# A change to a kernel

A Trainium2 kernel in raw Bass. Each change is traced through the code before it is run; then its result is given, and at the end why.

## The inputs

From the reference program:

~~~python
kernel_name = 'mk_metaformer_d1_conv_nhwc512_r4_652646'
~~~

The reference program's inputs, by name, type and shape:

~~~text
x: float32 [1, 32, 128, 128]
L0_conv_z2: float32 [1, 32, 128, 128]
L0_conv_z3: float32 [1, 32, 128, 128]
L0_conv_ln1_w: float32 [32]
L0_conv_ln1_b: float32 [32]
L0_conv_ln2_w: float32 [32]
L0_conv_ln2_b: float32 [32]
L0_conv_ln3_w: float32 [32]
L0_conv_ln3_b: float32 [32]
L0_conv_ln5_w: float32 [32]
L0_conv_ln5_b: float32 [32]
L0_conv_l1_w: float32 [32, 32]
L0_conv_l1_b: float32 [32]
L0_conv_l2_w: float32 [32, 32]
L0_conv_l2_b: float32 [32]
L0_conv_l3_w: float32 [32, 32]
L0_conv_l3_b: float32 [32]
L0_conv_l4_w: float32 [32, 32]
L0_conv_l4_b: float32 [32]
L0_conv_l5_w: float32 [32, 32]
L0_conv_l5_b: float32 [32]
L0_conv_g1_w: float32 [32, 32]
L0_conv_g1_b: float32 [32]
L0_conv_g2_w: float32 [32, 32]
L0_conv_g2_b: float32 [32]
L0_conv_g3_w: float32 [32, 32]
L0_conv_g3_b: float32 [32]
L0_conv_g4_w: float32 [32, 32]
L0_conv_g4_b: float32 [32]
L0_conv_g5_w: float32 [32, 32]
L0_conv_g5_b: float32 [32]
L0_ffn_W_g: float32 [128, 8]
L0_ffn_w1: float32 [8, 128, 512]
L0_ffn_b1: float32 [8, 512]
L0_ffn_w2: float32 [8, 512, 128]
L0_ffn_b2: float32 [8, 128]
~~~

## The kernel

This version passes the check below. Parts that the changes do not touch are left out, as marked.

~~~python
from contextlib import ExitStack
import concourse.bass as bass
from concourse import mybir
ALU = mybir.AluOpType
ACT = mybir.ActivationFunctionType
F32 = mybir.dt.float32
BF16 = mybir.dt.bfloat16
I32 = mybir.dt.int32
AX = mybir.AxisListType
P = 128
C = 32
Q = P // C
CH = P // Q
NCH = 4
SLOTS = 10
# ... lines 16 to 24 left out
EPS_C, EPS = 1e-6, 1e-5
def build(nc, x, z2, z3, conv_w, conv_b, ln_p, W_g, w1, b1, w2, b2, out):
    with ExitStack() as ctx:
        def sb(name, shape, dt=F32):
            return ctx.enter_context(nc.sbuf_tensor(name, shape, dt))
        def sem(name):
            return ctx.enter_context(nc.semaphore(name))
        bank = [ctx.enter_context(nc.psum_tensor(f"bank{i}", [P, 512], F32)) for i in range(8)]
        X = sb("X", [P, C, P])
        Z23 = sb("Z23", [P, 2, C, P])
        Z2, Z3 = Z23[:, 0], Z23[:, 1]
        ZA = sb("ZA", [P, C, P])
        ZB = sb("ZB", [P, C, P])
        ZD = sb("ZD", [P, P, C])
        p2T = sb("p2T", [P, C, P])
        p3T = sb("p3T", [P, C, P])
        z12, z13 = Z2, Z3
        R = sb("R", [P, SLOTS, Q, C])
        RS = sb("RS", [P, SLOTS, Q, C])
        lnp = sb("lnp", [P, 4, 2])
        lnb = sb("lnb", [P, 4, 96])
        braw = sb("braw", [96, SLOTS, C])
        ZDf = ZD[:].rearrange("p a b -> p (a b)")
        bsum = ZDf[0:96, 0:SLOTS * P].rearrange("p (s q c) -> p s q c", s=SLOTS, q=Q)
        bhi = ZDf[0:96, 2048:2048 + SLOTS * C * 2].bitcast(BF16)
        bmid = ZDf[0:96, 3072:3072 + SLOTS * C * 2].bitcast(BF16)
        BB = sb("BB", [96, SLOTS * P], BF16)
        pick3 = sb("pick3", [96, P], BF16)
        ident = sb("ident", [P, P])
        blk = sb("blk", [P, P])
        cen = sb("cen", [P, P])
        mhalf = sb("mhalf", [P, C])
        sq = sb("sq", [P, 2, 512])
        sd = sb("sd", [P, 2, 512])
        rn = sb("rn", [P, 2, 512])
        sg = sb("sg", [P, 2, 256])
        epsc = sb("epsc", [P, 1])
        bn = sb("bn", [P, C, 6])
        st = sb("st", [P, 8, C])
# ... lines 64 to 75 stand in the diff
        b1T = sb("b1T", [P, E_ * K_])
        b2s = sb("b2s", [P, E_ * P])
        XL = ZB
        XT = p2T
        BH = p3T[:].rearrange("p a b -> p (a b)").bitcast(BF16).rearrange("p (n b) -> p n b", b=P)
        AW = sb("AW", [P, TOP * C, 2, TILES], BF16)
        wg = sb("wg", [P, E_])
        ZAf = ZA[:].rearrange("p a b -> p (a b)")
# ... lines 84 to 114 left out
        Y1, Y2 = p2T, p3T
# ... lines 116 to 120 left out
        s = {n: sem(n) for n in (
            "w_in xr_out tbn tst trs xln txl txlc lgt rt_ rex wk rank vmm ve idx_set te_set cst b1_in b1_turned b1_set "
            "ftx fxc fw1 fm1 fad fge fm2 fy fsi fgi pool_go fin").split()}
# ... lines 124 to 134 stand in the diff
        def rsqrt(act, out, v, ready, count, done, before):
            act.preload_act_table_set("natural_log_exp_and_others")
            act.wait_ge(s[ready], count)
            act.activation(out, v, ACT.Ln).then_inc(s[done], 1)
            act.wait_ge(s[done], before + 1)
            act.activation(out, out, ACT.Exp, scale=-0.5).then_inc(s[done], 1)
        def elu_exp(act, n):
            act.wait_ge(s["um5"], n + 1)
            if n >= 2:
                act.wait_ge(s["y5"], n - 1)
            act.activation(ue[:, n % 2, :], um[:, n % 2, :], ACT.Exp).then_inc(s["ue5"], 1)
        def elu_add(dve, n):
# ... lines 147 to 155 stand in the diff
            dve.tensor_tensor(st[:, 1, :], me, mo, ALU.subtract).then_inc(s[tag], 1)
            dve.tensor_tensor(st[:, 3, :], ve, vo, ALU.add).then_inc(s[tag], 1)
            dve.wait_ge(s[tag], base + 3)
            dve.tensor_scalar(st[:, 2, :], st[:, 0, :], 0.5, None, ALU.mult)
            dve.scalar_tensor_tensor(st[:, 4, :], st[:, 1, :], 0.25, st[:, 1, :], ALU.mult, ALU.mult)\
                .then_inc(s[tag], 1)
            dve.tensor_scalar(st[:, 7, :], st[:, 3, :], 1.0 / P, eps, ALU.mult, ALU.add).then_inc(s[tag], 1)
            dve.wait_ge(s[tag], base + 5)
            dve.tensor_tensor(st[:, 5, :], st[:, 7, :], st[:, 4, :], ALU.add).then_inc(s[tag], 1)
# ... lines 165 to 168 left out
        def load_experts(eng, r, quad):
            _, vals = nc.values_load_multi_w_load_instructions(
                tile_e[0:1, bass.ds(BODY * r + 4 * quad, 4)], engines=(eng.engine,), min_val=0, max_val=E_ - 1,
                skip_runtime_bounds_check_because="the table's entries are a count of 0 to 8, cut at 7")
            for n, v in enumerate(vals):
                expert_of[4 * quad + n] = v
        def tiles(eng, experts, *stages):
            def body(r, first):
                for n in range(first, BODY):
# ... lines 178 to 181 left out
                    for stage, ahead in stages:
                        if not isinstance(r, int) or 0 <= BODY * r + n + ahead < TILES:
                            stage(r, n + ahead)
# ... lines 185 to 190 left out
        def logits(pe, n):
            pe.wait_ge(s["txlc"], n + 1)
            for c in range(4 * n, 4 * n + 4):
                mm = pe.matmul(bank[6][:, c * E_:(c + 1) * E_], XT[:, c, :], wg[:], start=True, stop=True)
# ... lines 195 to 211 stand in the diff
            sp.wait_ge(s["ein"], 8)
            sp.dma_start(w1s.rearrange("p (e f) -> p e f", e=E_), w1.rearrange("e h f -> h e f")).then_inc(s["w_in"], 16)
            sp.dma_start(w2s.rearrange("p (e k h) -> p e k h", e=E_, h=P), w2.rearrange("e (k p) h -> p e k h", p=P))\
                .then_inc(s["w_in"], 16)
            xr = xrows.ap().rearrange("(c i) j -> i c j", i=P)
            for n in range(4):
                sp.wait_ge(s["xln"], 8 * n + 8)
                sp.dma_start(xr[:, 8 * n:8 * n + 8, :], XL[:, 8 * n:8 * n + 8, :]).then_inc(s["xr_out"], 16)
            for u in range(RING):
                sp.wait_ge(sct[u], 16 * (TILES // RING))
            yr = yrows.ap()[0:TOP * C * P, :].rearrange("(k c i) j -> k i c j", k=TOP, i=P)
            for n in range(4):
                for k, Y in enumerate((Y1, Y2)):
                    sp.dma_start(Y[:, 8 * n:8 * n + 8, :], yr[k][:, 8 * n:8 * n + 8, :]).then_inc(y_in[n], 16)
            for n in range(4):
                sp.wait_ge(s["fin"], 16 * (n + 1))
                sp.dma_start(out_v[:, 8 * n:8 * n + 8, :], X[:, 8 * n:8 * n + 8, :]).then_inc(s["out_done"], 16)
            sp.wait_ge(s["out_done"], 64)
        @block.gpsimd
        def _(pool):
            pool.memset(R[:], 0.0).then_inc(s["r_zero"], 1)
            pool.memset(ident[:], 0.0).then_inc(s["ones_set"], 1)
            pool.wait_ge(s["ones_set"], 1)
            pool.affine_select(out=ident[:], in_=ident[:], compare_op=ALU.not_equal, fill=1.0, base=0,
# ... lines 236 to 243 left out
            pool.iota(spare[:], pattern=[[P, TILES]], base=(TOP * C + 1) * P, channel_multiplier=1, **imp)\
                .then_inc(s["cst"], 1)
# ... lines 246 to 251 stand in the diff
                pool.sem_inc(s["pool_go"], 1)
                pool.indirect_dma_start(out=xg[:, n % RING, :], out_offset=None, in_=xrows.ap(),
# ... lines 254 to 263 left out
            tiles(pool, False, (gather, 5), (scatter, 0))
        @block.tensor
# ... lines 266 to 297 stand in the diff
                    o = bank[4 + m % 4][:, 256 * h:256 * h + 256]
                    pe.matmul(o, z[:, 2 * m + h, :], RS[:, a:a + 2].rearrange("p s q c -> p (s q c)"),
# ... lines 300 to 325 stand in the diff
            pe.wait_ge(s["t1c"], 7)
            pe.transpose(bank[0][:, 0:E_ * K_], b1r[:], ident[0:E_ * K_, 0:E_ * K_]).then_inc(s["b1_turned"], 1)
            for n in range(C):
# ... lines 329 to 333 left out
                pe.matmul(bank[4 + n % 4][:, :], ZB[:, n, :], RS[:, 0:4].rearrange("p s q c -> p (s q c)"),
                          start=True, stop=False)
                pe.matmul(bank[4 + n % 4][:, :], pick3[:], BB[:, 0:512], start=False, stop=True)\
                    .then_inc(s["pra"], 1)
                g = n // 4
# ... lines 339 to 346 stand in the diff
                if n % 4 == 3:
                    mm.then_inc(s["g5mm"], 1)
            pe.wait_ge(s["gata"], C)
            for n in range(8):
                pe.wait_ge(s["tzc"] if n >= 2 else s["b1_set"], n - 1 if n >= 2 else 1)
                for v in range(4):
                    mm = pe.transpose(bank[n % 2][:, v * P:(v + 1) * P], z13[:, 4 * n + v, :], ident[:])
                mm.then_inc(s["tz"], 1)
            pe.wait_ge(s["tzc"], 8)
            for n in range(8):
                if n >= 4:
                    pe.wait_ge(s["einc"], n - 3)
                d = slice(64 * (n // 4), 64 * (n // 4) + 64)
                for v in range(8):
                    c = 8 * (n % 4) + v
                    o = bank[4 + n % 4][:, v * 64:(v + 1) * 64]
                    pe.matmul(o, p2T[:, c, :], z12[:, c, d], start=True, stop=False)
# ... lines 364 to 389 stand in the diff
                    pe.wait_ge(s["txlc"], n - 1)
                for v in range(4):
                    mm = pe.transpose(bank[4 + n % 2][:, v * P:(v + 1) * P], XL[:, 4 * n + v, :], ident[:])
# ... lines 393 to 399 left out
            pe.wait_ge(s["mh_set"], 14)
# ... lines 401 to 408 left out
            def x_turn(r, n):
                pe.wait_ge(g_in[n % RING], 16 * (BODY // RING * r + n // RING + 1))
                past(pe, s["fxc"], r, n - 1)
                pe.transpose(bank[n % 2][:, 0:P], xg[:, n % RING, :], ident[:]).then_inc(s["ftx"], 1)
# ... lines 413 to 426 left out
                                   w2s[:, bass.ds(e * F + k * P, P)], start=(k == 0), stop=(k == K_ - 1))
                mm.then_inc(s["fm2"], 1)
# ... lines 429 to 453 stand in the diff
                    act.wait_ge(s["gate" + tag], m - 1)
                elif before:
                    act.wait_ge(s["gate2"], 15 + m)
# ... lines 457 to 481 stand in the diff
            act.activation(b1T[:], bank[0][:, 0:E_ * K_], ACT.Copy).then_inc(s["b1_set"], 1)
            for n in range(C):
# ... lines 484 to 491 left out
                if n % 4 == 3:
                    g = n // 4
                    act.wait_ge(s["g5mm"], g + 1)
                    act.activation(sig5[:, 16 * g:16 * g + 16, :].rearrange("p j c -> p (j c)"),
                                   bank[2 + g % 2][:, :], ACT.Sigmoid).then_inc(s["g5s"], 1)
            for n in range(8):
                act.wait_ge(s["tz"], n + 1)
                act.activation(ZD[:].rearrange("p a b -> p (a b)")[:, 512 * n:512 * n + 512], bank[n % 2][:, :],
# ... lines 500 to 527 stand in the diff
                act.activation(XT[:, 4 * n:4 * n + 4, :].rearrange("p a b -> p (a b)"), bank[4 + n % 2][:, :],
                               ACT.Copy).then_inc(s["txlc"], 1)
            act.wait_ge(s["rt_"], 2)
            act.activation(rt[:, 1, :], rt[:, 0, :], ACT.Exp).then_inc(s["rex"], 1)
# ... lines 532 to 543 left out
        def _(dve):
            dve.memset(mhalf[:], -0.5).then_inc(s["mh_set"], 1)
            dve.memset(pick3[:], 0.0).then_inc(s["mh_set"], 1)
            dve.memset(epsc[:], EPS).then_inc(s["mh_set"], 1)
            dve.memset(BB[:], 0.0).then_inc(s["mh_set"], 1)
            dve.memset(ones[:], 1.0).then_inc(s["mh_set"], 1)
            dve.memset(zero256[:], 0.0).then_inc(s["mh_set"], 1)
            dve.memset(blk[:], 0.0).then_inc(s["mh_set"], 1)
            dve.wait_ge(s["mh_set"], 7)
            for k in range(3):
                dve.memset(pick3[32 * k:32 * k + 1, :], 1.0).then_inc(s["mh_set"], 1)
            for q in range(Q):
                d = slice(q * C, (q + 1) * C)
                dve.memset(blk[d, d], 1.0 / C).then_inc(s["mh_set"], 1)
            dve.wait_ge(s["ones_set"], 2)
            dve.wait_ge(s["mh_set"], 10 + Q)
            dve.tensor_tensor(cen[:], ident[:], blk[:], ALU.subtract).then_inc(s["consts"], 1)
            dve.wait_ge(s["lnp_in"], 64)
            for g in range(4):
                dve.tensor_copy(lnb[:, g, :], lnp[:, g, 1:2].to_broadcast([P, 96])).then_inc(s["lnb_set"], 1)
            dve.wait_ge(s["diag_in"], 64)
# ... lines 565 to 593 stand in the diff
                    ins = dve.tensor_tensor(
                        dst[:].rearrange("p c (q i) -> p i q c", q=Q)[:, 2 * m + h],
# ... lines 596 to 652 stand in the diff
                    ins = dve.tensor_tensor(
                        Z23[:, h, :, 4 * n:4 * n + 4].rearrange("p c j -> p j c"),
# ... lines 655 to 682 stand in the diff
            dve.wait_ge(s["tbn"], C)
            row_stats(dve, EPS, "tst", 0)
            dve.wait_ge(s["trs"], 2)
            for c in range(C):
                dve.tensor_scalar(XL[:, c, :], X[:, c, :], st[:, 2, c:c + 1], st[:, 6, c:c + 1],
                                  ALU.subtract, ALU.mult).then_inc(s["xln"], 1)
# ... lines 689 to 695 left out
            def over_e(v):
                return v.unsqueeze(2).to_broadcast([P, C, E_])
            def over_c(v):
                return v.unsqueeze(1).to_broadcast([P, C, E_])
# ... lines 700 to 702 left out
            step(dve.tensor_reduce(rs_[:, 0, :], L, AX.X, ALU.max))
            step(dve.tensor_tensor(ce(0), L, over_e(rs_[:, 0, :]), ALU.subtract))
            dve.wait_ge(s["rex"], 1)
            step(dve.tensor_reduce(rs_[:, 1, :], ce(1), AX.X, ALU.add))
            step(dve.reciprocal(rs_[:, 2, :], rs_[:, 1, :]))
            step(dve.tensor_tensor(ce(2), ce(1), over_e(rs_[:, 2, :]), ALU.mult))
            for k in range(TOP):
                src, hot = ce(2 + k), ce(4 + k)
                step(dve.tensor_reduce(prob[:, k, :], src, AX.X, ALU.max))
                step(dve.tensor_tensor(ce(6), src, over_e(prob[:, k, :]), ALU.is_equal))
                step(dve.tensor_tensor(ce(6), ce(6), over_c(w8[:]), ALU.mult))
                step(dve.tensor_reduce(rs_[:, 3, :], ce(6), AX.X, ALU.max))
                step(dve.tensor_tensor(hot, over_c(w8[:]), over_e(rs_[:, 3, :]), ALU.is_equal))
                if k + 1 < TOP:
                    step(dve.scalar_tensor_tensor(ce(3), hot, -2.0, src, ALU.mult, ALU.add))
            dve.tensor_tensor(M_[:], rt[:, 4, :], rt[:, 5, :], ALU.add).then_inc(s["wk"], 1)
# ... lines 719 to 721 left out
            step(dve.tensor_tensor_scan(rt[:, 7, :], rt[:, 6, :], zero256[:], 0.0, ALU.add, ALU.add))
            step(dve.tensor_tensor(rt[:, 8, :], rt[:, 7, :], rt[:, 6, :], ALU.subtract))
            step(dve.tensor_tensor(re_[:, 0, :], ec[7][:, :, C - 1], ec[8][:, :, 0], ALU.subtract))
            step(dve.tensor_tensor(ec[9], re_[:, 0, :].unsqueeze(2).to_broadcast([P, E_, C]),
                                   thr[:].unsqueeze(1).to_broadcast([P, E_, C]), ALU.is_gt))
            step(dve.tensor_reduce(re_[:, 1, :], ec[9], AX.X, ALU.add))
            step(dve.tensor_tensor_scan(re_[:, 2, :], re_[:, 1, :], zero256[:, 0:E_], 0.0, ALU.add, ALU.add))
            step(dve.tensor_tensor(re_[:, 3, :], re_[:, 2, :], re_[:, 1, :], ALU.subtract))
            step(dve.scalar_tensor_tensor(re_[:, 4, :], re_[:, 3, :], float(P), ec[8][:, :, 0], ALU.mult, ALU.subtract))
            step(dve.tensor_tensor(ec[10], ec[8], re_[:, 4, :].unsqueeze(2).to_broadcast([P, E_, C]), ALU.add))
            step(dve.tensor_tensor(ce(11), bank[7][:, 0:256].rearrange("p (c e) -> p c e", e=E_),
                                   rt[:, 10, :].rearrange("p (e c) -> p c e", c=C), ALU.add))
            for k in range(TOP):
                step(dve.tensor_tensor(ce(6), ce(4 + k), ce(11), ALU.mult))
                step(dve.tensor_reduce(slot[:, k, :], ce(6), AX.X, ALU.add))
# ... lines 737 to 741 left out
            dve.tensor_tensor(BH, slota[:, 1, :].unsqueeze(2).to_broadcast([P, n2, P]),
                              iota_w[:].unsqueeze(1).to_broadcast([P, n2, P]), ALU.is_equal).then_inc(s["vmm"], 1)
            dve.tensor_tensor(AW[:, :, 0, :], slota[:, 0, :].unsqueeze(2).to_broadcast([P, n2, TILES]),
                              iota_w[:, 0:TILES].unsqueeze(1).to_broadcast([P, n2, TILES]), ALU.is_equal)\
                .then_inc(s["vmm"], 1)
            dve.wait_ge(s["vmm"], 2)
            dve.tensor_scalar(AW[:, :, 1, :], AW[:, :, 0, :], iota_p[:, 0:1], None, ALU.mult).then_inc(s["vmm"], 1)
            dve.wait_ge(s["vmm"], 3)
            dve.tensor_tensor(AW[:, :, 0, :], AW[:, :, 0, :], cnum[:].unsqueeze(2).to_broadcast([P, n2, TILES]),
                              ALU.mult).then_inc(s["vmm"], 1)
            dve.tensor_tensor(te, re_[:, 2, :].unsqueeze(1).to_broadcast([P, ROWS_, E_]),
                              iota_w[:, 0:ROWS_].unsqueeze(2).to_broadcast([P, ROWS_, E_]), ALU.is_le)\
                .then_inc(s["te_set"], 1)
            dve.wait_ge(s["te_set"], 1)
            dve.tensor_reduce(tef[:], te, AX.X, ALU.add).then_inc(s["te_set"], 1)
# ... lines 757 to 760 left out
            step(dve.scalar_tensor_tensor(vt[:, 1, :], bank[0][:, 0:TILES], float(P), vt[:, 0, :], ALU.mult, ALU.add))
            step(dve.scalar_tensor_tensor(vt[:, 2, :], vt[:, 1, :], float(P), spare[:], ALU.is_lt, ALU.mult))
            step(dve.tensor_scalar(vt[:, 3, :], vt[:, 1, :], -float(P), None, ALU.add))
            dve.tensor_tensor(idx[:, 1, :], vt[:, 3, :], vt[:, 2, :], ALU.add).then_inc(s["te_set"], 1)
            step(dve.tensor_scalar(vt[:, 5, :], vt[:, 3, :], 0.0, None, ALU.max))
            step(dve.tensor_scalar(vt[:, 4, :], vt[:, 5, :], float(C * P), -float(C * P), ALU.is_ge, ALU.mult))
            dve.tensor_tensor(idx[:, 0, :], vt[:, 5, :], vt[:, 4, :], ALU.add).then_inc(s["te_set"], 1)
# ... lines 768 to 781 left out
            def add_b1(r, n):
# ... lines 783 to 785 left out
                dve.tensor_tensor(hs[:, n % 2, :].rearrange("p (k t) -> p k t", k=K_),
                                  bank[2 + n % 2][:, :].rearrange("p (k t) -> p k t", k=K_),
                                  b1T[:, bass.ds(e * K_, K_)].unsqueeze(2).to_broadcast([P, K_, P]), ALU.add)\
                    .then_inc(s["fad"], 1)
            def add_b2(r, n):
                e = expert_of[n]
                dve.wait_ge(s["fm2"], BODY * r + n + 1)
                dve.tensor_tensor(ys[:, n % RING, :], bank[6 + n % 2][:, 0:P], b2s[:, bass.ds(e * P, P)], ALU.add)\
                    .then_inc(s["fy"], 1)
            tiles(dve, True, (gather_index, 6), (x_copy, 2), (add_b1, 1), (scatter_index, 0), (add_b2, 0))
            for n in range(4):
                dve.wait_ge(y_in[n], 32)
                for k, Y in enumerate((Y1, Y2)):
                    for c in range(8 * n, 8 * n + 8):
                        if k:
                            dve.wait_ge(s["fin"], 16 * n + c - 8 * n + 1)
                        dve.scalar_tensor_tensor(X[:, c, :], Y[:, c, :], prob[:, k, c:c + 1], X[:, c, :],
                                                 ALU.mult, ALU.add).then_inc(s["fin"], 1)
def kernel(**inputs):
# ... lines 805 to 809 left out
    arrays = {
        "x": np.asarray(inputs["x"]), "z2": c["z2"], "z3": c["z3"],
        "conv_w": np.stack([c[n + "_w"] for n in names], axis=1),
# ... lines 813 to 827 left out
~~~

## The check

Each version is built for the chip and then run in the instruction-level simulator with its race detector on. The run must end, and the outputs must be finite and agree with the reference within bounds. A version can fail by a data race, a semaphore race, a deadlock, NaN or inf, wrong values, a read of memory that it has not written, or a refusal by the build. The simulator fills memory that was never written with NaN and refuses most reads of bytes that still belong to an earlier tile.

## Change 1, to the kernel above

~~~diff
--- before.py
+++ after.py
@@ -64,12 +64,15 @@
         mu = sb("mu", [P, P])
         var = sb("var", [P, P])
         rsd = sb("rsd", [P, P])
-        um, ue = sq, sd
-        Asq = ctx.enter_context(nc.sbuf_tensor("Asq", [P, 2, CH * C], F32))
         sig5 = ZA[:].rearrange("p a b -> p (a b)").rearrange("p (j c) -> p j c", c=C)
-        Zt = ZB
-        p3j = p3T[:].rearrange("p a b -> p (a b)").rearrange("p (j c) -> p j c", c=C)
+        Zt = ZB[:].rearrange("p a b -> p (a b)").rearrange("p (j c) -> p j c", c=C)
         T5 = p2T
+        elu_b = p3T[:].rearrange("p a b -> p (a b)")[:, 0:2048].rearrange("p (k n f) -> p k n f", k=2, n=2)
+        um, ue = elu_b[:, 0], elu_b[:, 1]
+        NZ = 16
+        cen_bank = [0, 1, 4, 5, 6, 7]
+        BIAS_BANK = [6, 7, 7, 5, 5]
+        BIAS_COL = [0, 0, 128, 0, 256]
         w1s = Z2.rearrange("p c j -> p (c j)")
         w2s = Z3.rearrange("p c j -> p (c j)")
         b1r = sb("b1r", [E_ * K_, P])
@@ -124,11 +127,11 @@
         s |= {n: sem(n) for n in (
             "wts_in ones_set r_zero diag_in lnp_in braw_in x_in z2_in z3_in "
             "consts lnb_set bias_mm bsum_set b_step bb_set rs_set mh_set "
-            "cen2 sq2 var2 sd2 rn2 zn2 cen3 sq3 var3 sd3 rn3 zn3 "
+            "cenz sqz varz lnz rnz zn "
             "pr2 sg2 gate2 pr3 sg3 gate3 "
             "xbn xst xrs z1 amu acen asq avar ars anorm "
             "t1 t1c pra sga gata g5mm g5s tz tzc ein einc "
-            "mu5 cen5 sq5 var5 rs5 norm5 t5 t5c pr5 u5 um5 ue5 y5 x2 out_done").split()}
+            "t5 t5c cen5 sq5 var5 ln5 rn5 norm5 pr5 u5 um5 ue5 y5 x2 out_done").split()}
         block = ctx.enter_context(nc.Block())
         x_v = x.rearrange("a c i j -> i (a c) j")
         out_v = out.rearrange("a c i j -> i (a c) j")
@@ -147,9 +150,10 @@
             U = sig5[:, 16 * n:16 * n + 16, :].rearrange("p j c -> p (j c)")
             dve.wait_ge(s["ue5"], n + 1)
             dve.scalar_tensor_tensor(U, ue[:, n % 2, :], -1.0, U, ALU.add, ALU.max).then_inc(s["y5"], 1)
-            dve.wait_ge(s["y5"], n + 1)
+        def x_add(pool, n):
+            pool.wait_ge(s["y5"], n + 1)
             xs = X[:, :, 16 * n:16 * n + 16].rearrange("p c j -> p j c")
-            dve.tensor_tensor(xs, xs, sig5[:, 16 * n:16 * n + 16, :], ALU.add).then_inc(s["x2"], 1)
+            pool.tensor_tensor(xs, xs, sig5[:, 16 * n:16 * n + 16, :], ALU.add).then_inc(s["x2"], 1)
         def row_stats(dve, eps, tag, base):
             me, mo, ve, vo = bn[:, :, 1], bn[:, :, 4], bn[:, :, 2], bn[:, :, 5]
             dve.tensor_tensor(st[:, 0, :], me, mo, ALU.add).then_inc(s[tag], 1)
@@ -195,17 +199,9 @@
             mm.then_inc(s["lgt"], 1)
         @block.sync
         def _(sp):
-            sp.wait_ge(s["r_zero"], 1)
-            for q in range(Q):
-                sp.dma_start(R[q * C:(q + 1) * C, :, q, :], conv_w).then_inc(s["diag_in"], 16)
-            for q in range(Q):
-                sp.dma_start(lnp[q * C:(q + 1) * C, :, :], ln_p).then_inc(s["lnp_in"], 16)
-            sp.dma_start(braw[:, :, :], conv_b.partition_broadcast(96)).then_inc(s["braw_in"], 16)
-            for q in range(Q):
-                sp.dma_start(Z2[q * C:(q + 1) * C, :, :], z2[0, :, q * C:(q + 1) * C, :]).then_inc(s["z2_in"], 16)
-            sp.dma_start(X[:, :, :], x_v).then_inc(s["x_in"], 16)
-            for q in range(Q):
-                sp.dma_start(Z3[q * C:(q + 1) * C, :, :], z3[0, :, q * C:(q + 1) * C, :]).then_inc(s["z3_in"], 16)
+            for z, src, tag in ((Z2, z2, "z2_in"), (Z3, z3, "z3_in")):
+                for q in range(Q):
+                    sp.dma_start(z[q * C:(q + 1) * C, :, :], src[0, :, q * C:(q + 1) * C, :]).then_inc(s[tag], 16)
             sp.dma_start(b1r[:], b1.rearrange("e (k f) -> (e k) f", k=K_)).then_inc(s["b1_in"], 16)
             sp.dma_start(wg[:], W_g).then_inc(s["w_in"], 16)
             sp.dma_start(b2s[:], b2.rearrange("e h -> (e h)").partition_broadcast(P)).then_inc(s["w_in"], 16)
@@ -246,6 +242,25 @@
             pool.iota(cnum[:], pattern=[[1, TOP * C]], base=1, channel_multiplier=0, **imp).then_inc(s["cst"], 1)
             pool.iota(w8[:], pattern=[[-1, E_]], base=E_, channel_multiplier=0, **imp).then_inc(s["cst"], 1)
             pool.iota(thr[:], pattern=[[P, C]], base=0, channel_multiplier=0, **imp).then_inc(s["cst"], 1)
+            pool.wait_ge(s["xrs"], 2)
+            for c in range(C):
+                pool.tensor_scalar(ZA[:, c, :], X[:, c, :], st[:, 2, c:c + 1], st[:, 6, c:c + 1],
+                                   ALU.subtract, ALU.mult).then_inc(s["z1"], 1)
+            pool.wait_ge(s["z1"], C)
+            for k in range(NCH):
+                d = slice(k * CH, (k + 1) * CH)
+                pool.wait_ge(s["amu"], 2 * k + 2)
+                pool.tensor_tensor(ZA[:, :, d], ZA[:, :, d], mu[:, d].unsqueeze(1).to_broadcast([P, C, CH]),
+                                   ALU.subtract).then_inc(s["acen"], 1)
+            pool.wait_ge(s["acen"], NCH)
+            pool.wait_ge(s["ars"], 2)
+            pool.wait_ge(s["bb_set"], 3)
+            for k in range(NCH):
+                d = slice(k * CH, (k + 1) * CH)
+                pool.tensor_tensor(ZD[:, d, :], ZA[:, :, d].rearrange("p c j -> p j c"),
+                                   rsd[:, d].unsqueeze(2).to_broadcast([P, CH, C]), ALU.mult).then_inc(s["anorm"], 1)
+            for n in range(8):
+                x_add(pool, n)
             def gather(r, n):
                 pool.wait_ge(s["fgi"], BODY * r + n + 1)
                 past(pool, s["ftx"], r, n - RING + 1)
@@ -266,32 +281,34 @@
         def _(pe):
             pe.wait_ge(s["diag_in"], 64)
             pe.wait_ge(s["lnb_set"], 4)
-            for n, (g, a, b, bk) in enumerate([(0, 0, 4, 0), (0, 4, 5, 1), (1, 5, 7, 2), (2, 7, 9, 3), (3, 9, 10, 4)]):
-                pe.matmul(bank[bk][0:96, 0:(b - a) * P], lnb[:, g, :], R[:, a:b].rearrange("p s q c -> p (s q c)"),
-                          start=True, stop=True).then_inc(s["bias_mm"], 1)
-            def norm(zin, z, tag):
-                pe.wait_ge(s["consts"], 1)
-                pe.wait_ge(s[zin], 64)
-                def centre(n):
-                    if n >= 2:
-                        pe.wait_ge(s["zn" + tag], n - 1)
-                    pe.matmul(bank[n % 2][:, :], cen[:], z[:, 4 * n:4 * n + 4, :].rearrange("p i j -> p (i j)"),
-                              start=True, stop=True).then_inc(s["cen" + tag], 1)
-                centre(0)
-                for n in range(8):
-                    if n < 7:
-                        centre(n + 1)
-                    pe.wait_ge(s["sq" + tag], n + 1)
-                    if n >= 2:
-                        pe.wait_ge(s["sd" + tag], n - 1)
-                    pe.matmul(bank[2 + n % 2][:, :], blk[:], sq[:, n % 2, :], start=True, stop=True)\
-                        .then_inc(s["var" + tag], 1)
+            for n, (g, a, b) in enumerate([(0, 0, 4), (0, 4, 5), (1, 5, 7), (2, 7, 9), (3, 9, 10)]):
+                pe.matmul(bank[BIAS_BANK[n]][0:96, BIAS_COL[n]:BIAS_COL[n] + (b - a) * P], lnb[:, g, :],
+                          R[:, a:b].rearrange("p s q c -> p (s q c)"), start=True, stop=True).then_inc(s["bias_mm"], 1)
+            def centre(g):
+                pe.wait_ge(s["z2_in" if g < 8 else "z3_in"], 64)
+                if g == 3:
+                    pe.wait_ge(s["bsum_set"], 5)
+                if g >= 6:
+                    pe.wait_ge(s["zn"], g - 5)
+                pe.matmul(bank[cen_bank[g % 6]][:, :], cen[:], Z23[:, g // 8, 4 * (g % 8):4 * (g % 8) + 4, :]
+                          .rearrange("p i j -> p (i j)"), start=True, stop=True).then_inc(s["cenz"], 1)
+            pe.wait_ge(s["consts"], 1)
+            centre(0)
+            centre(1)
+            for g in range(NZ):
+                if g + 2 < NZ:
+                    centre(g + 2)
+                pe.wait_ge(s["sqz"], g + 1)
+                if g >= 2:
+                    pe.wait_ge(s["lnz"], g - 1)
+                pe.matmul(bank[2 + g % 2][:, :], blk[:], sq[:, g % 2, :], start=True, stop=True)\
+                    .then_inc(s["varz"], 1)
             def proj(z, tag, a, m, before):
                 if before + m >= 4:
                     pe.wait_ge(s["gate2"], min(16, before + m - 3))
                     if before + m - 3 > 16:
                         pe.wait_ge(s["gate3"], before + m - 3 - 16)
-                pe.wait_ge(s["zn" + tag], m // 2 + 1)
+                pe.wait_ge(s["zn"], NZ)
                 pe.wait_ge(s["bb_set"], 3)
                 pe.wait_ge(s["rs_set"], 4)
                 for h in range(2):
@@ -300,26 +317,21 @@
                               start=True, stop=False)
                     mm = pe.matmul(o, pick3[:], BB[:, a * P:(a + 2) * P], start=False, stop=True)
                 mm.then_inc(s["pr" + tag], 1)
-            pe.wait_ge(s["bsum_set"], 5)
-            norm("z2_in", Z2, "2")
             for m in range(16):
                 proj(Z2, "2", 5, m, 0)
-            norm("z3_in", Z3, "3")
+            for m in range(16):
+                proj(Z3, "3", 7, m, 16)
             def t1(k):
                 pe.wait_ge(s["anorm"], k + 1)
                 for h in range(2):
                     n = 2 * k + h
                     if n >= 2:
                         pe.wait_ge(s["t1c"], n - 1)
-                    else:
-                        pe.wait_ge(s["zn3"], 8)
                     for v in range(4):
                         j0 = (4 * n + v) * 4
                         mm = pe.transpose(bank[n % 2][:, v * P:(v + 1) * P],
                                           ZD[:, j0:j0 + 4, :].rearrange("p j c -> p (j c)"), ident[:])
                     mm.then_inc(s["t1"], 1)
-            for m in range(16):
-                proj(Z3, "3", 7, m, 16)
             for k in range(NCH):
                 t1(k)
             pe.wait_ge(s["b1_in"], 16)
@@ -339,8 +351,6 @@
                 if n % 4 == 0:
                     if g >= 2:
                         pe.wait_ge(s["g5s"], g - 1)
-                    else:
-                        pe.wait_ge(s["zn3"], 8)
                 o = bank[2 + g % 2][:, (n % 4) * P:(n % 4 + 1) * P]
                 pe.matmul(o, ZB[:, n, :], RS[:, 4].rearrange("p q c -> p (q c)"), start=True, stop=False)
                 mm = pe.matmul(o, pick3[:], BB[:, 512:640], start=False, stop=True)
@@ -364,26 +374,39 @@
                     mm = pe.matmul(o, ZDf[:, c * P:(c + 1) * P], p3T[:, c, d], start=False, stop=True)
                 mm.then_inc(s["ein"], 1)
             def t5(n):
-                pe.wait_ge(s["norm5"], n // 2 + 1)
                 if n >= 2:
                     pe.wait_ge(s["t5c"], n - 1)
+                else:
+                    pe.wait_ge(s["einc"], 8)
                 for v in range(4):
-                    j0 = (4 * n + v) * 4
                     mm = pe.transpose(bank[n % 2][:, v * P:(v + 1) * P],
-                                      p3j[:, j0:j0 + 4, :].rearrange("p j c -> p (j c)"), ident[:])
+                                      Zt[:, 16 * n + 4 * v:16 * n + 4 * v + 4, :].rearrange("p j c -> p (j c)"),
+                                      ident[:])
                 mm.then_inc(s["t5"], 1)
-            t5(0)
-            for n in range(8):
-                if n < 7:
-                    t5(n + 1)
+            def centre5(n):
                 pe.wait_ge(s["t5c"], n + 1)
+                if n >= 2:
+                    pe.wait_ge(s["norm5"], n - 1)
+                pe.matmul(bank[2 + n % 2][:, :], cen[:], T5[:, 4 * n:4 * n + 4, :].rearrange("p a b -> p (a b)"),
+                          start=True, stop=True).then_inc(s["cen5"], 1)
+            def var5(n):
+                pe.wait_ge(s["sq5"], n + 1)
+                if n >= 2:
+                    pe.wait_ge(s["ln5"], n - 1)
+                pe.matmul(bank[4 + n % 2][:, :], blk[:], sq[:, n % 2, :], start=True, stop=True).then_inc(s["var5"], 1)
+            def proj5(n):
+                pe.wait_ge(s["norm5"], n + 1)
                 if n >= 2:
                     pe.wait_ge(s["u5"], n - 1)
                 for v in range(4):
-                    o = bank[2 + n % 2][:, v * P:(v + 1) * P]
+                    o = bank[6 + n % 2][:, v * P:(v + 1) * P]
                     pe.matmul(o, T5[:, 4 * n + v, :], RS[:, 9].rearrange("p q c -> p (q c)"), start=True, stop=False)
                     mm = pe.matmul(o, pick3[:], BB[:, 9 * P:10 * P], start=False, stop=True)
                 mm.then_inc(s["pr5"], 1)
+            for n in range(-2, 9):
+                for stage, ahead in ((t5, 2), (centre5, 1), (var5, 0), (proj5, -1)):
+                    if 0 <= n + ahead < 8:
+                        stage(n + ahead)
             for n in range(8):
                 pe.wait_ge(s["xln"], 4 * n + 4)
                 if n >= 2:
@@ -429,25 +452,33 @@
             tiles(pe, True, (x_turn, 2), (up, 1), (down, 0))
         @block.scalar
         def _(act):
-            def norm(tag):
-                act.preload_act_table_set("natural_log_exp_and_others")
-                act.wait_ge(s["mh_set"], 7)
-                def square(n):
-                    act.wait_ge(s["cen" + tag], n + 1)
-                    if n >= 2:
-                        act.wait_ge(s["var" + tag], n - 1)
-                    act.activation(sq[:, n % 2, :], bank[n % 2][:, :], ACT.Square).then_inc(s["sq" + tag], 1)
-                square(0)
-                for n in range(8):
-                    if n < 7:
-                        square(n + 1)
-                    act.wait_ge(s["var" + tag], n + 1)
-                    if n >= 2:
-                        act.wait_ge(s["zn" + tag], n - 1)
-                    act.activation(sd[:, n % 2, :], bank[2 + n % 2][:, :], ACT.Ln, bias=epsc[:, 0:1])\
-                        .then_inc(s["sd" + tag], 1)
-                    act.wait_ge(s["sd" + tag], n + 1)
-                    act.activation(rn[:, n % 2, :], sd[:, n % 2, :], ACT.Exp, scale=-0.5).then_inc(s["rn" + tag], 1)
+            for q in range(Q):
+                act.dma_start(lnp[q * C:(q + 1) * C, :, :], ln_p).then_inc(s["lnp_in"], 16)
+            act.wait_ge(s["r_zero"], 1)
+            for q in range(Q):
+                act.dma_start(R[q * C:(q + 1) * C, :, q, :], conv_w).then_inc(s["diag_in"], 16)
+            act.dma_start(braw[:, :, :], conv_b.partition_broadcast(96)).then_inc(s["braw_in"], 16)
+            act.dma_start(X[:, :, :], x_v).then_inc(s["x_in"], 16)
+            act.preload_act_table_set("natural_log_exp_and_others")
+            act.wait_ge(s["mh_set"], 7)
+            def square(g):
+                act.wait_ge(s["cenz"], g + 1)
+                if g >= 2:
+                    act.wait_ge(s["varz"], g - 1)
+                act.activation(sq[:, g % 2, :], bank[cen_bank[g % 6]][:, :], ACT.Square).then_inc(s["sqz"], 1)
+            square(0)
+            for g in range(NZ):
+                if g + 1 < NZ:
+                    square(g + 1)
+                act.wait_ge(s["varz"], g + 1)
+                if g >= 2:
+                    act.wait_ge(s["zn"], g - 1)
+                act.activation(sd[:, g % 2, :], bank[2 + g % 2][:, :], ACT.Ln, bias=epsc[:, 0:1])\
+                    .then_inc(s["lnz"], 1)
+                act.wait_ge(s["lnz"], g + 1)
+                act.activation(rn[:, g % 2, :], sd[:, g % 2, :], ACT.Exp, scale=-0.5).then_inc(s["rnz"], 1)
+                if g == 11:
+                    rsqrt(act, st[:, 6, :], st[:, 5, :], "xst", 6, "xrs", 0)
             def sigma(tag, m, before):
                 act.wait_ge(s["pr" + tag], m + 1)
                 if m >= 2:
@@ -457,25 +488,22 @@
                 act.activation(sg[:, m % 2, :].rearrange("p (h n) -> p h n", h=2),
                                bank[4 + m % 4][:].rearrange("p (h t n) -> p h t n", h=2, t=2)[:, :, 1, :],
                                ACT.Sigmoid).then_inc(s["sg" + tag], 1)
-            norm("2")
-            for m in range(16):
-                sigma("2", m, 0)
-            rsqrt(act, st[:, 6, :], st[:, 5, :], "xst", 6, "xrs", 0)
-            norm("3")
             def t1_copy(n):
                 act.wait_ge(s["t1"], n + 1)
                 act.activation(ZB[:, 4 * n:4 * n + 4, :].rearrange("p a b -> p (a b)"), bank[n % 2][:, :], ACT.Copy)\
                     .then_inc(s["t1c"], 1)
             for m in range(16):
-                sigma("3", m, 16)
-                if 5 <= m < 9:
-                    k = m - 5
+                sigma("2", m, 0)
+                if 4 <= m < 8:
+                    k = m - 4
                     act.wait_ge(s["acen"], k + 1)
                     act.activation(ZB[:].rearrange("p a b -> p (a b)")[:, k * CH * C:(k + 1) * CH * C],
                                    ZA[:, :, k * CH:(k + 1) * CH].rearrange("p c j -> p j c"), ACT.Square)\
                         .then_inc(s["asq"], 1)
                 if m == 11:
                     rsqrt(act, rsd[:], var[:], "avar", 8, "ars", 0)
+            for m in range(16):
+                sigma("3", m, 16)
             for n in range(8):
                 t1_copy(n)
             act.wait_ge(s["b1_turned"], 1)
@@ -500,28 +528,34 @@
                                ACT.Copy).then_inc(s["tzc"], 1)
             def z_copy(n):
                 act.wait_ge(s["ein"], n + 1)
-                act.activation(Zt[:, 8 * (n % 4):8 * (n % 4) + 8, 64 * (n // 4):64 * (n // 4) + 64],
+                act.activation(Zt[:, 64 * (n // 4):64 * (n // 4) + 64, 8 * (n % 4):8 * (n % 4) + 8]
+                               .rearrange("p j c -> p c j"),
                                bank[4 + n % 4][:, :].rearrange("p (c j) -> p c j", c=8), ACT.Copy).then_inc(s["einc"], 1)
-            def squares5(k):
-                act.wait_ge(s["cen5"], k + 1)
-                if k >= 2:
-                    act.wait_ge(s["var5"], 2 * k - 2)
-                act.activation(Asq[:, k % 2, :].rearrange("p (j c) -> p j c", c=C),
-                               Zt[:, :, k * CH:(k + 1) * CH].rearrange("p c j -> p j c"), ACT.Square)\
-                    .then_inc(s["sq5"], 1)
             for n in range(8):
                 z_copy(n)
-            for h in range(2):
-                squares5(2 * h)
-                squares5(2 * h + 1)
-                rsqrt(act, rsd[:, 64 * h:64 * h + 64], var[:, 64 * h:64 * h + 64], "var5", 4 * h + 4, "rs5", 2 * h)
-            for n in range(8):
+            def t5_copy(n):
                 act.wait_ge(s["t5"], n + 1)
                 act.activation(T5[:, 4 * n:4 * n + 4, :].rearrange("p a b -> p (a b)"), bank[n % 2][:, :],
                                ACT.Copy).then_inc(s["t5c"], 1)
-                if n:
-                    elu_exp(act, n - 1)
-            elu_exp(act, 7)
+            def square5(n):
+                act.wait_ge(s["cen5"], n + 1)
+                if n >= 2:
+                    act.wait_ge(s["var5"], n - 1)
+                act.activation(sq[:, n % 2, :], bank[2 + n % 2][:, :], ACT.Square).then_inc(s["sq5"], 1)
+            def rsqrt5(n):
+                act.wait_ge(s["var5"], n + 1)
+                if n >= 2:
+                    act.wait_ge(s["norm5"], n - 1)
+                act.activation(sd[:, n % 2, :], bank[4 + n % 2][:, :], ACT.Ln, bias=epsc[:, 0:1]).then_inc(s["ln5"], 1)
+                act.wait_ge(s["ln5"], n + 1)
+                act.activation(rn[:, n % 2, :], sd[:, n % 2, :], ACT.Exp, scale=-0.5).then_inc(s["rn5"], 1)
+            act.preload_act_table_set("natural_log_exp_and_others")
+            for n in range(-2, 10):
+                for stage, ahead in ((t5_copy, 2), (square5, 1), (rsqrt5, 0)):
+                    if 0 <= n + ahead < 8:
+                        stage(n + ahead)
+                if 0 <= n - 2 < 8:
+                    elu_exp(act, n - 2)
             rsqrt(act, st[:, 6, :], st[:, 5, :], "tst", 6, "trs", 0)
             for n in range(8):
                 act.wait_ge(s["txl"], n + 1)
@@ -565,29 +599,43 @@
             for g, (a, b) in enumerate(GROUPS):
                 dve.tensor_scalar(RS[:, a:b], R[:, a:b], lnp[:, g, 0:1], None, ALU.mult).then_inc(s["rs_set"], 1)
             dve.wait_ge(s["braw_in"], 16)
-            for n, (a, b, bk) in enumerate([(0, 4, 0), (4, 5, 1), (5, 7, 2), (7, 9, 3), (9, 10, 4)]):
+            for n, (a, b) in enumerate([(0, 4), (4, 5), (5, 7), (7, 9), (9, 10)]):
                 dve.wait_ge(s["bias_mm"], n + 1)
-                dve.tensor_tensor(bsum[:, a:b], bank[bk][0:96, 0:(b - a) * P].rearrange("p (s q c) -> p s q c", q=Q, c=C),
+                dve.tensor_tensor(bsum[:, a:b], bank[BIAS_BANK[n]][0:96, BIAS_COL[n]:BIAS_COL[n] + (b - a) * P]
+                                  .rearrange("p (s q c) -> p s q c", q=Q, c=C),
                                   braw[:, a:b].unsqueeze(2).to_broadcast([96, b - a, Q, C]), ALU.add)\
                     .then_inc(s["bsum_set"], 1)
-            dve.wait_ge(s["bsum_set"], 5)
             bs = bsum[:].rearrange("p s q c -> p (s q c)")
-            dve.tensor_copy(bhi[:], bs).then_inc(s["b_step"], 1)
-            dve.wait_ge(s["b_step"], 1)
-            dve.tensor_tensor(bs, bs, bhi[:], ALU.subtract).then_inc(s["b_step"], 1)
-            dve.wait_ge(s["b_step"], 2)
-            dve.tensor_copy(bmid[:], bs).then_inc(s["b_step"], 1)
-            dve.wait_ge(s["b_step"], 3)
-            dve.tensor_tensor(bs, bs, bmid[:], ALU.subtract).then_inc(s["b_step"], 1)
-            dve.wait_ge(s["mh_set"], 7)
-            dve.wait_ge(s["b_step"], 4)
-            dve.tensor_copy(BB[0:1, :], bhi[0:1, :]).then_inc(s["bb_set"], 1)
-            dve.tensor_copy(BB[32:33, :], bmid[32:33, :]).then_inc(s["bb_set"], 1)
-            dve.tensor_copy(BB[64:65, :], bs[64:65, :]).then_inc(s["bb_set"], 1)
-            def norm(z, tag, n):
-                dve.wait_ge(s["rn" + tag], n + 1)
-                dve.tensor_tensor(z[:, 4 * n:4 * n + 4, :].rearrange("p i j -> p (i j)"), bank[n % 2][:, :],
-                                  rn[:, n % 2, :], ALU.mult).then_inc(s["zn" + tag], 1)
+            for g in range(NZ):
+                dve.wait_ge(s["rnz"], g + 1)
+                dve.tensor_tensor(Z23[:, g // 8, 4 * (g % 8):4 * (g % 8) + 4, :].rearrange("p i j -> p (i j)"),
+                                  bank[cen_bank[g % 6]][:, :], rn[:, g % 2, :], ALU.mult).then_inc(s["zn"], 1)
+                if 2 <= g < 10:
+                    if g == 2:
+                        dve.wait_ge(s["x_in"], 16)
+                    for c in range(4 * (g - 2), 4 * (g - 2) + 4):
+                        dve.bn_stats(bn[:, c, :], X[:, c, :]).then_inc(s["xbn"], 1)
+                if g == 9:
+                    dve.wait_ge(s["xbn"], C)
+                    row_stats(dve, EPS_C, "xst", 0)
+                if g == 0:
+                    dve.wait_ge(s["bsum_set"], 5)
+                    dve.tensor_copy(bhi[:], bs).then_inc(s["b_step"], 1)
+                if g == 10:
+                    dve.wait_ge(s["b_step"], 1)
+                    dve.tensor_tensor(bs, bs, bhi[:], ALU.subtract).then_inc(s["b_step"], 1)
+                if g == 11:
+                    dve.wait_ge(s["b_step"], 2)
+                    dve.tensor_copy(bmid[:], bs).then_inc(s["b_step"], 1)
+                if g == 12:
+                    dve.wait_ge(s["b_step"], 3)
+                    dve.tensor_tensor(bs, bs, bmid[:], ALU.subtract).then_inc(s["b_step"], 1)
+                if g == 13:
+                    dve.wait_ge(s["mh_set"], 7)
+                    dve.wait_ge(s["b_step"], 4)
+                    dve.tensor_copy(BB[0:1, :], bhi[0:1, :]).then_inc(s["bb_set"], 1)
+                    dve.tensor_copy(BB[32:33, :], bmid[32:33, :]).then_inc(s["bb_set"], 1)
+                    dve.tensor_copy(BB[64:65, :], bs[64:65, :]).then_inc(s["bb_set"], 1)
             def gate(dst, tag, m):
                 dve.wait_ge(s["sg" + tag], m + 1)
                 for h in range(2):
@@ -596,57 +644,27 @@
                         bank[4 + m % 4][:, 256 * h:256 * h + P].rearrange("p (q c) -> p q c", q=Q),
                         sg[:, m % 2, h * P:(h + 1) * P].rearrange("p (q c) -> p q c", q=Q), ALU.mult)
                 ins.then_inc(s["gate" + tag], 1)
-            for n in range(8):
-                norm(Z2, "2", n)
-            dve.wait_ge(s["x_in"], 16)
             for m in range(16):
                 gate(p2T, "2", m)
-                for c in (2 * m, 2 * m + 1):
-                    dve.bn_stats(bn[:, c, :], X[:, c, :]).then_inc(s["xbn"], 1)
-            dve.wait_ge(s["xbn"], C)
-            row_stats(dve, EPS_C, "xst", 0)
-            for n in range(8):
-                norm(Z3, "3", n)
-                if n == 0:
-                    dve.wait_ge(s["xrs"], 2)
-                for c in range(4 * n, 4 * n + 4):
-                    dve.tensor_scalar(ZA[:, c, :], X[:, c, :], st[:, 2, c:c + 1], st[:, 6, c:c + 1],
-                                      ALU.subtract, ALU.mult).then_inc(s["z1"], 1)
-            def channel_mean(src, k, tag):
+                k = m % 4
                 d = slice(k * CH, (k + 1) * CH)
-                dve.tensor_reduce(mu[:, d], src[:, :, d].rearrange("p c j -> p j c"), AX.X, ALU.add)\
-                    .then_inc(s[tag], 1)
-                dve.wait_ge(s[tag], 2 * k + 1)
-                dve.tensor_scalar(mu[:, d], mu[:, d], 1.0 / C, None, ALU.mult).then_inc(s[tag], 1)
-            def channel_centre(src, k, tag_mu, tag):
-                d = slice(k * CH, (k + 1) * CH)
-                dve.wait_ge(s[tag_mu], 2 * k + 2)
-                dve.tensor_tensor(src[:, :, d], src[:, :, d], mu[:, d].unsqueeze(1).to_broadcast([P, C, CH]),
-                                  ALU.subtract).then_inc(s[tag], 1)
-            def channel_var(sq, k, tag_sq, tag):
-                d = slice(k * CH, (k + 1) * CH)
-                dve.wait_ge(s[tag_sq], k + 1)
-                dve.tensor_reduce(var[:, d], sq.rearrange("p (j c) -> p j c", c=C), AX.X, ALU.add)\
-                    .then_inc(s[tag], 1)
-                dve.wait_ge(s[tag], 2 * k + 1)
-                dve.tensor_scalar(var[:, d], var[:, d], 1.0 / C, EPS, ALU.mult, ALU.add).then_inc(s[tag], 1)
-            def channel_norm(dst, src, k, tag_rs, count, tag):
-                d = slice(k * CH, (k + 1) * CH)
-                dve.wait_ge(s[tag_rs], count)
-                dve.tensor_tensor(dst[:, d, :], src[:, :, d].rearrange("p c j -> p j c"),
-                                  rsd[:, d].unsqueeze(2).to_broadcast([P, CH, C]), ALU.mult).then_inc(s[tag], 1)
-            dve.wait_ge(s["z1"], C)
+                if m < 4:
+                    if m == 0:
+                        dve.wait_ge(s["z1"], C)
+                    dve.tensor_reduce(mu[:, d], ZA[:, :, d].rearrange("p c j -> p j c"), AX.X, ALU.add)\
+                        .then_inc(s["amu"], 1)
+                    dve.wait_ge(s["amu"], 2 * k + 1)
+                    dve.tensor_scalar(mu[:, d], mu[:, d], 1.0 / C, None, ALU.mult).then_inc(s["amu"], 1)
+                if 6 <= m < 10:
+                    k = m - 6
+                    d = slice(k * CH, (k + 1) * CH)
+                    dve.wait_ge(s["asq"], k + 1)
+                    dve.tensor_reduce(var[:, d], ZB[:].rearrange("p a b -> p (a b)")[:, k * CH * C:(k + 1) * CH * C]
+                                      .rearrange("p (j c) -> p j c", c=C), AX.X, ALU.add).then_inc(s["avar"], 1)
+                    dve.wait_ge(s["avar"], 2 * k + 1)
+                    dve.tensor_scalar(var[:, d], var[:, d], 1.0 / C, EPS, ALU.mult, ALU.add).then_inc(s["avar"], 1)
             for m in range(16):
                 gate(p3T, "3", m)
-                k = m % 4
-                if m < 4:
-                    channel_mean(ZA, k, "amu")
-                elif m < 8:
-                    channel_centre(ZA, k, "amu", "acen")
-                elif m < 12:
-                    channel_var(ZB[:].rearrange("p a b -> p (a b)")[:, k * CH * C:(k + 1) * CH * C], k, "asq", "avar")
-                else:
-                    channel_norm(ZD, ZA, k, "ars", 2, "anorm")
             for n in range(C):
                 dve.wait_ge(s["sga"], n + 1)
                 for h in range(2):
@@ -655,28 +673,26 @@
                         bank[4 + n % 4][:, 256 * h:256 * h + P].rearrange("p (j c) -> p j c", c=C),
                         sg[:, n % 2, h * P:(h + 1) * P].rearrange("p (j c) -> p j c", c=C), ALU.mult)
                 ins.then_inc(s["gata"], 1)
-            for h in range(2):
-                dve.wait_ge(s["einc"], 4 * h + 4)
-                for k in (2 * h, 2 * h + 1):
-                    channel_mean(Zt, k, "mu5")
-                for k in (2 * h, 2 * h + 1):
-                    channel_centre(Zt, k, "mu5", "cen5")
-                for k in (2 * h, 2 * h + 1):
-                    channel_var(Asq[:, k % 2, :], k, "sq5", "var5")
-                for k in (2 * h, 2 * h + 1):
-                    channel_norm(p3j, Zt, k, "rs5", 2 * h + 2, "norm5")
-            for n in range(8):
+            def norm5(n):
+                dve.wait_ge(s["rn5"], n + 1)
+                dve.tensor_tensor(T5[:, 4 * n:4 * n + 4, :].rearrange("p a b -> p (a b)"), bank[2 + n % 2][:, :],
+                                  rn[:, n % 2, :], ALU.mult).then_inc(s["norm5"], 1)
+            def elu_u(n):
                 dve.wait_ge(s["pr5"], n + 1)
                 if n >= 2:
                     dve.wait_ge(s["ue5"], n - 1)
                 dve.wait_ge(s["g5s"], 8)
                 U = sig5[:, 16 * n:16 * n + 16, :].rearrange("p j c -> p (j c)")
-                dve.tensor_tensor(U, bank[2 + n % 2][:, :], U, ALU.mult).then_inc(s["u5"], 1)
+                dve.tensor_tensor(U, bank[6 + n % 2][:, :], U, ALU.mult).then_inc(s["u5"], 1)
                 dve.wait_ge(s["u5"], n + 1)
                 dve.tensor_scalar(um[:, n % 2, :], U, 0.0, None, ALU.min).then_inc(s["um5"], 1)
-                if n:
-                    elu_add(dve, n - 1)
-            elu_add(dve, 7)
+            for n in range(0, 10):
+                if n < 8:
+                    norm5(n)
+                if 0 <= n - 1 < 8:
+                    elu_u(n - 1)
+                if 0 <= n - 2 < 8:
+                    elu_add(dve, n - 2)
             dve.wait_ge(s["x2"], 8)
             for c in range(C):
                 dve.bn_stats(bn[:, c, :], X[:, c, :]).then_inc(s["tbn"], 1)
~~~

### Trace

1. Hunks in order.
- Aliases: `um, ue` move into `p3T`, `Asq` goes, `Zt` becomes a (j c) view of `ZB`, and `cen_bank`, `BIAS_BANK`, `BIAS_COL` appear.
- Semaphores: `cenz sqz varz lnz rnz zn` replace the per-tensor sets; `ln5 rn5` replace `mu5 rs5`.
- `x_add` moves to Pool.
- SP loses the loads of R, lnp, braw and X, which go to ACT.
- Pool gains z1, centring, anorm and x_add.
- PE: bias matmuls in banks 6, 7, 7, 5, 5; one 16-group norm; both projections back to back; stage 5 is t5, centre5, var5, proj5.
- ACT and DVE get the matching loops.

2. Bias banks. PE writes n=1 to bank 7 columns 0:128 and n=2 to bank 7 columns 128:384. It writes n=3 to bank 5 columns 0:256 and n=4 to columns 256:384. DVE reads n=1 after `dve.wait_ge(s["bias_mm"], n + 1)`, a value of 2. Can PE still be writing n=2 in bank 7? No wait orders that pair, nor n=3's read against n=4's write. The columns are disjoint, so no byte is shared and the second `start=True` clears bits, not data. The Trainium skill's PSUM page says a TensorE write and a VectorE read of one bank and quadrant collide if simultaneous, even at disjoint columns. On timing, before reading bank 7 DVE runs four RS scalings, waits for `braw_in` (issued behind R), and reads all 512 columns of bank 6. PE spends that span on the bias matmuls, 256 columns of n=2 among them. Overlap is therefore unlikely but not excluded. This remains an open risk.

3. Reuse after the bias. Centres 0, 1, 2 use banks 0, 1, 4, and centre 3 uses bank 5 behind `if g == 3: pe.wait_ge(s["bsum_set"], 5)`. All five DVE adds precede DVE's group loop, so there is no cycle. Centres 4 and 5 use banks 6 and 7 later on PE. Closed.

4. Norm loop. g=0: PE issues centre 2, waits `sqz` 1, writes bank 2. ACT squares 0 and 1, then Ln and Exp 0. DVE norm 0 waits `rnz` 1. g=6: bank 0 again, waiting `zn` 1, which is norm 0's release. g=15: bank 4 waits `zn` 10, and group 9 used bank 4. `sq` is released by `varz` g-1, banks 2/3 by `lnz` g-1, `sd`/`rn` by `zn` g-1. PE issues centre g+2 before waiting for square g, and it needs only `zn` g-3. No cycle.

5. Row statistics. DVE handles c = 4(g-2)..4(g-2)+3 for g=2..9, giving 0..31. `row_stats` at g=9 brings `xst` to 6. ACT's rsqrt at g=11 waits for 6, and DVE needs only `rnz` 10 to get there. X has `x_in` 16 before the first read at g=2. Pool waits `xrs` 2; st[:, 2] precedes later DVE increments in ACT's chain on a strict FIFO queue. Closed.

6. Bias split through ZD. bsum takes 0:1280, bhi 2048:2688, bmid 3072:3712 in fp32 words. The steps run at g=0, 10, 11, 12, 13, each behind `b_step`. Could Pool's anorm overwrite ZD early? `pool.wait_ge(s["bb_set"], 3)` closes it.

7. Projections. `pe.wait_ge(s["zn"], NZ)` means banks 4..7 and 0..3 have no outstanding norm readers. That also covers the removed `zn3` waits for t1 and the gates' banks 2/3, since `zn` 16 implies every Ln finished.

8. The first channel norm. Pool writes 32 planes of ZA. DVE at m=0 waits `z1` 32, reduces chunk k and scales to `amu` 2k+2, then Pool centres that chunk. Neighbouring chunks are disjoint. ACT squares k at m=4+k behind `acen` k+1. DVE reduces at m=6+k behind `asq`. ACT's rsqrt at m=11 waits `avar` 8, done at DVE m=9. Gate 9 needs only sigma 9, issued before. Pool anorm waits `acen` 4 and `ars` 2, and PE's t1 waits `anorm`. ACT cannot overwrite ZB before `avar` 8. It cannot overwrite ZA before the t1 chain ends with `anorm` 4. Pool's operands are SBUF, and each core's reads stay in its own partitions. Closed.

9. Stage 5 layout. z_copy writes 64 j by 8 c, viewed as (c j), matching the bank's (c j). Transposing 4 j by 32 c gives partition (j c), so `cen` and `blk` with 32-wide blocks average over c. `epsc` holds EPS, as the removed code used. Values agree.

10. Stage 5 banks. t5(0), t5(1) wait `einc` 8, so banks 4..7 and ZB are ready; ACT queue order puts `tzc` before that. Centre uses 2/3 released by `norm5` n-1, var 4/5 by `ln5` n-1, proj 6/7 by `u5` n-1. `g5s` precedes `t5c` on ACT, so banks 2/3 are free at centre5(0). T5 overwrites p2T only after the `ein` matmuls.

11. Deadlock by hand. PE at trip 3: t5(5) needs `t5c` 4, centre5(4) needs `t5c` 5 and `norm5` 3, var5(3) needs `sq5` 4, proj5(2) needs `u5` 1. ACT's trip 2 supplies t5_copy(4), square5(3) and rsqrt5(2). DVE trip 2 gives norm5(2), elu_u(1), elu_add(0), with `ue5` 1 from ACT trip 2. The last trips are ACT 9 with elu_exp(7) and DVE 9 with elu_add(7). No cycle.

12. ELU buffers. um/ue occupy p3T words 0:2048. The first write follows `pr5`, hence `einc` 8, hence all p3T reads. um is released by `ue5` n-1, ue by `y5` n-1. BH overwrites p3T after `x2` 8, which implies every `y5`.

13. x_add on Pool. It waits `y5` n+1, reads sig5 and writes X. DVE waits `x2` 8 before bn_stats, which covers X and the reuse of ZB as XL. Pool's iotas precede it and the gathers follow it, so nothing earlier needs Pool. The unseen Pool lines are unchanged.

14. Loads. R still follows `r_zero`, now waited on by ACT; readers wait the same counts of 64, 64, 16 and 16. No printed line still uses a removed semaphore or `Asq`.

15. Dependencies, layouts and bank reuse close. The riskiest access is DVE's read of bank 7 columns 0:128 beside PE's write of columns 128:384. Bytes are disjoint, and DVE's preceding scalings, the braw wait and the bank 6 read make simultaneity unlikely. A pass is forecast, with a bank conflict as the main alternative.

Verdict before the run: it passes the check (chance of passing: 66 in 100).

### Result

The version failed with a data race.

~~~text
PsumBankConflict: PSUM bank conflict (core 0): DVE READ(bank7) and the earlier PE WRITE(bank7) both use PSUM bank 7, partitions 0-31, and nothing orders them: the earlier instruction is PE instruction #3 and engine DVE is only synchronized with PE instructions through #2.
Prior Instruction I-503 :  PE Matmult out=[dt.float32@bank7_set+128:[[512, 96], [1, 256]]] in=[dt.float32@R_set+640:[[1280, 128], [1, 256]], dt.float32@lnb_set+96:[[384, 128], [1, 96]]] start_tensor_calc=True stop_tensor_calc=True tile_size=(128, 128) tile_position=(0, 0)  update:S[bias_mm]++1
Current Instruction I-3703 : DVE TensorTensor wait:S[bias_mm]>=2 out=[dt.float32@ZD_set+512:[[4096, 96], [1, 128]]] in=[dt.float32@bank7_set:[[512, 96], [1, 128]], dt.float32@braw_set+128:[[320, 96], [32, 1], [0, 4], [1, 32]]] op=AluOpType.add  update:S[bsum_set]++1
~~~

## Trying a fix

Step 2 found this fault: I-3703 is DVE's n=1 read, released by `bias_mm` 2, and I-503 is PE's n=2 write, number #3, both in bank 7. The n=3/n=4 pair in bank 5 has the same slip. Each read must await its bank's last writer.

~~~diff
--- before.py
+++ after.py
@@ -601,5 +601,5 @@
             dve.wait_ge(s["braw_in"], 16)
             for n, (a, b) in enumerate([(0, 4), (4, 5), (5, 7), (7, 9), (9, 10)]):
-                dve.wait_ge(s["bias_mm"], n + 1)
+                dve.wait_ge(s["bias_mm"], (1, 3, 3, 5, 5)[n])
                 dve.tensor_tensor(bsum[:, a:b], bank[BIAS_BANK[n]][0:96, BIAS_COL[n]:BIAS_COL[n] + (b - a) * P]
                                   .rearrange("p (s q c) -> p s q c", q=Q, c=C),
~~~

Bank 7 is read only after both of its matmuls, and bank 5 only after both of its own. The five bias matmuls wait for nothing from DVE between them, so counts 3 and 5 are always reached. Centre 3 still waits `bsum_set` 5 before any of these banks is reused. No buffer is added. The remaining risk is a second fault in the long reordered norm, Pool or stage 5 code, where recounting found no cycle. Chance of passing: 83 in 100.

The patched version passed the check.

The run confirms that with waits of 3 for bank 7 and 5 for bank 5 nothing else in the change fails the check; the patched version was not run on a chip. The patch cures the fault. It gives up the overlap of DVE's n=1 and n=3 adds with PE's n=2 and n=4 matmuls. The packed banks and the rest of the change stay. The try's "Each read must await its bank's last writer" is too strict: PE could instead hold n=2 back for `bsum_set` 2 and n=4 for `bsum_set` 4, which orders the same pairs the other way.

## Why change 1 failed

The rule goes by bank and partitions, not by bytes: the Trainium skill's PSUM page says that a TensorE write and a VectorE read of one bank and quadrant collide even at disjoint columns. Before the change the five outputs had banks 0 to 4 to themselves, so n + 1 sufficed.

On a chip, accesses that coincide raise `PSUM_COLLISION` and spoil the read, by that page. The missing order is therefore a real hazard there, but whether the two would coincide depends on timing; not run.

The trace in hindsight. Step 2 found the exact pair, wrote that no wait orders it, and cited the bank rule. It then set the finding aside with "Overlap is therefore unlikely but not excluded", and step 15 forecast a pass on that. The assumption was that an unlikely overlap might escape. The stated check runs a race detector, and the message says "nothing orders them": order decides, not elapsed time. `dve.wait_ge(s["bias_mm"], n + 1)` beside `BIAS_BANK` showed this before the run. None of the four RS scalings, the braw wait and the bank 6 read waits for the third matmul to complete.

Step 2's remark on bank 5 holds too: n=3 waits 4 while the fifth matmul may still write columns 256:384. The patched version waits 5 there.

Step 8 closed Pool's reads with "each core's reads stay in its own partitions". The quoted remark is true because those operands all span 128 partitions from start 0, but what orders Pool's reads of ZA after its own writes here is `pool.wait_ge(s["z1"], C)` and `pool.wait_ge(s["acen"], NCH)`.

Step 4 has a wrong bank number: `cen_bank[15 % 6]` and `cen_bank[9 % 6]` are both 5, so centre 15 reuses bank 5, not bank 4. Its wait of `zn` 10 is still the release of group 9, so the conclusion stands. Step 6 puts every bias step behind `b_step`; the one at g=0 waits for `bsum_set` 5 instead, which is the order it needs.

To carry over. When matmul outputs that had a PSUM bank each are packed into shared banks, check that every reader on another engine is ordered, before or after, with each matmul that writes the same 32-partition quadrants of its bank, even at disjoint columns. An argument that the overlap is improbable does not order the accesses.
